# A change to a kernel

A Trainium2 kernel in raw Bass. Each change is traced through the code before it is run; then its result is given, and at the end why.

## The inputs

The reference program's inputs, by name, type and shape:

~~~text
x: float32 [64, 32, 256]
ctx_768: float32 [64, 257, 192]
L0_xattn_Wq: float32 [256, 256]
L0_xattn_bq: float32 [256]
L0_xattn_Wk: float32 [192, 256]
L0_xattn_bk: float32 [256]
L0_xattn_Wv: float32 [192, 256]
L0_xattn_bv: float32 [256]
L0_xattn_Wo: float32 [256, 256]
L0_xattn_bo: float32 [256]
L0_attn_Wq: float32 [256, 256]
L0_attn_bq: float32 [256]
L0_attn_Wk: float32 [256, 256]
L0_attn_bk: float32 [256]
L0_attn_Wv: float32 [256, 256]
L0_attn_bv: float32 [256]
L0_attn_Wo: float32 [256, 256]
L0_attn_bo: float32 [256]
L0_ffn_w_shared_in: float32 [256, 512]
L0_ffn_w_shared_out: float32 [256, 256]
L0_ffn_w1_shared: float32 [256, 512]
L0_ffn_w2: float32 [8, 256, 256]
L0_ffn_w_gate: float32 [256, 8]
L0_ffn_gate_bias: float32 [8]
~~~

## The kernel

This version passes the check below. Parts that the changes do not touch are left out, as marked.

~~~python
import concourse.bass as bass
from concourse import mybir
from contextlib import ExitStack
f32 = mybir.dt.float32
f32r = mybir.dt.float32r
ALU = mybir.AluOpType
ACT = mybir.ActivationFunctionType
AX = mybir.AxisListType
B, T, D = 64, 32, 256
S, C = 257, 192
H, HD = 16, 16
P = 128
TOK = B * T
NT = TOK // P
G = P // T
NG = B // G
HG = P // T
NHG = H // HG
DC = D // P
KT = 2
E, HID = 8, 256
# ... lines 22 to 27 left out
def perceiver_kernel(nc, x, ctx, xwq, xbq, xwk, xbk, xwv, xbv, xwo, xbo, awq, abq, awk, abk, awv, abv,
                     awo, abo, w_in, w_out, w1, w2, w_gate, gate_bias, out):
    stack = ExitStack()
    with stack:
        def sb(name, shape, dt=f32, on=stack):
            return on.enter_context(nc.sbuf_tensor(name, shape, dt))
        def sem(name, on=stack):
            return on.enter_context(nc.semaphore(name))
        pb = stack.enter_context(nc.psum_tensor("pb", [P, 8, 512], f32))
        ident = sb("ident", [P, P])
# ... lines 38 to 52 left out
        raw_in = sem("raw_in")
        ROWS = (slice(0, 64), slice(64, P))
        RAW_LOADS = 13
        def apart(eng):
            eng.nop(nofuse=True)
        cross = ExitStack()
        with cross:
            def sc(name, shape, dt=f32):
                return sb(name, shape, dt, cross)
# ... lines 62 to 70 left out
            CXl = [sc(f"CXl{k}", [P, 2, KT, P]) for k in range(2)]
            CXh = [sc(f"CXh{k}", [P, KT, 2, C - P]) for k in range(2)]
            ctx_in = [sem(f"ctx_in{k}", cross) for k in range(2)]
            ctx_v = ctx[:, 0:KT * P, :].rearrange("b (p t) c -> b p t c", t=KT)
            LOADS = 64
            def load_context(sp, n, k):
                for x in range(2):
                    src = ctx_v[n * 2 + x] if isinstance(n, int) else ctx_v[bass.ds(n * 2 + x, 1)].rearrange("a p t c -> p (a t) c")
                    sp.dma_start(CXl[k][:, x], src[:, :, 0:P]).then_inc(ctx_in[k], 16)
                    sp.dma_start(CXh[k][:, :, x], src[:, :, P:C]).then_inc(ctx_in[k], 16)
            pro = ExitStack()
            with pro:
# ... lines 83 to 103 left out
                x_in = [sem(f"x_in{b}", pro) for b in range(4)]
                wq_in, kv_in, bias_in, cl_in = (sem(n, pro) for n in ("wq_in", "kv_in", "bias_in", "cl_in"))
                consts, const_step = (sem(n, pro) for n in ("consts", "const_step"))
                stats, aggr, eps_added, rstd_ready, shift_step, xn_dve, xn_act, bq_scaled = (
                    sem(n, pro) for n in ("stats", "aggr", "eps_added", "rstd_ready", "shift_step", "xn_dve", "xn_act", "bq_scaled"))
                xt_done, xt_hi, xt_lo, q_done, q_hi, q_lo = (
                    sem(n, pro) for n in ("xt_done", "xt_hi", "xt_lo", "q_done", "q_hi", "q_lo"))
                wq_hi, wq_lo, kv_hi, kv_lo = (sem(n, pro) for n in ("wq_hi", "wq_lo", "kv_hi", "kv_lo"))
                cl_t, cl_hi, cl_lo, left_k, left_v, kl_hi, kl_lo = (
                    sem(n, pro) for n in ("cl_t", "cl_hi", "cl_lo", "left_k", "left_v", "kl_hi", "kl_lo"))
                x_v = x.rearrange("b t d -> (b t) d").rearrange("(n p) d -> p n d", p=P)
                with nc.Block() as block:
                    @block.sync
                    def _(sp):
                        sp.dma_start(X[:, 0:4, :], x_v[:, 0:4, :]).then_inc(x_in[0], 16)
                        sp.dma_start(wqraw[:], xwq.rearrange("(c p) n -> p c n", p=P)).then_inc(wq_in, 16)
                        for b in range(1, 4):
                            sp.dma_start(X[:, 4 * b:4 * b + 4, :], x_v[:, 4 * b:4 * b + 4, :]).then_inc(x_in[b], 16)
                        for k, w in enumerate((xwk, xwv)):
                            sp.dma_start(kvraw[:, k, 0, :], w[0:P, :]).then_inc(kv_in, 16)
                            sp.dma_start(kvraw[0:64, k, 1, :], w[P:C, :]).then_inc(kv_in, 16)
                            sp.dma_start(kvraw[64:P, k, 1, :], w[P:C, :]).then_inc(kv_in, 16)
                        sp.dma_start(ctxl[:], ctx[:, LAST, :]).then_inc(cl_in, 16)
# ... lines 127 to 129 left out
                    def _(pool):
# ... lines 131 to 153 left out
                        for b in range(4):
# ... lines 155 to 160 left out
                            nc.gpsimd.tensor_tensor(shift[:, t], mean_var[:, t, 0], rstd[:, t], ALU.mult).then_inc(shift_step, 1)
                            pool.wait_ge(shift_step, 2 * b + 1)
                            nc.gpsimd.tensor_scalar(shift[:, t], shift[:, t], -1.0, None, ALU.mult).then_inc(shift_step, 1)
                    @block.scalar
                    def _(act):
# ... lines 166 to 171 left out
                        def split_x(b):
                            for c in range(DC):
                                act.wait_ge(xt_done, 2 * b + c + 1)
                                nc.scalar.activation(xTh[:, c, 512 * b:512 * b + 512], pb[:, 2 * (b % 2) + c, :],
                                                     ACT.Copy).then_inc(xt_hi, 1)
# ... lines 177 to 182 left out
                        nc.scalar.activation(WQh[:], wqraw[:], ACT.Copy, scale=-SCALE).then_inc(wq_hi, 1)
# ... lines 184 to 194 left out
                        nc.scalar.activation(KVh[:], kvraw[:], ACT.Copy).then_inc(kv_hi, 1)
                        act.wait_ge(cl_t, 1)
                        nc.scalar.activation(CL[:, 0, :], pb[:, 6, 0:B], ACT.Copy)
                        nc.scalar.activation(CL[0:64, 2, :], pb[0:64, 6, B:2 * B], ACT.Copy).then_inc(cl_hi, 1)
# ... lines 199 to 209 left out
                    def _(dve):
# ... lines 211 to 225 left out
                        def split_x(b):
                            for c in range(DC):
                                dve.wait_ge(xt_hi, 2 * b + c + 1)
                                nc.vector.tensor_tensor(xTl[:, c, 512 * b:512 * b + 512], pb[:, 2 * (b % 2) + c, :],
                                                        xTh[:, c, 512 * b:512 * b + 512].bitcast(f32),
                                                        ALU.subtract).then_inc(xt_lo, 1)
                        def split_q(b):
                            for co in range(DC):
                                dve.wait_ge(q_hi, 2 * b + co + 1)
                                nc.vector.scalar_tensor_tensor(QTl[:, co, 512 * b:512 * b + 512], pb[:, 4 + co, :], bq4[:, co:co + 1],
                                                               QTh[:, co, 512 * b:512 * b + 512].bitcast(f32),
                                                               ALU.add, ALU.subtract).then_inc(q_lo, 1)
                        statistics(0)
                        dve.wait_ge(wq_hi, 1)
                        nc.vector.scalar_tensor_tensor(WQl[:], wqraw[:], -SCALE, WQh[:].bitcast(f32), ALU.mult, ALU.subtract).then_inc(wq_lo, 1)
# ... lines 241 to 246 left out
                        nc.vector.tensor_scalar(bq4[:], bq[:], -SCALE, None, ALU.mult).then_inc(bq_scaled, 1)
# ... lines 248 to 260 left out
                        nc.vector.tensor_tensor(CL[0:64, 3, :], pb[0:64, 6, B:2 * B], CL[0:64, 2, :].bitcast(f32),
                                                ALU.subtract).then_inc(cl_lo, 1)
# ... lines 263 to 275 left out
                    def _(pe):
# ... lines 277 to 306 left out
                        nc.tensor.transpose(pb[0:64, 6, B:2 * B], ctxl[:, P:C], ident[0:B, 0:B]).then_inc(cl_t, 1)
# ... lines 308 to 326 left out
            NP = B // 2
            TR = [sc(f"TR{k}", [P, 2, 3 * KT * P], f32r) for k in range(2)]
            KR = [sc(f"KR{k}", [P, DC, 2, 2, SP_], f32r) for k in range(2)]
            VR = [sc(f"VR{k}", [P, 2, KT, D]) for k in range(2)]
            QB = [sc(f"QB{k}", [P, 2, DC, HG, T], f32r) for k in range(2)]
            SC = [sc(f"SC{k}", [P, NHG, S]) for k in range(2)]
            PR = [sc(f"PR{k}", [P, NHG, S]) for k in range(2)]
            PTs = [sc(f"PTs{k}", [P, KT, NHG * P]) for k in range(2)]
            PL = sc("PL", [P, NHG, G])
            neg_max = [sc(f"neg_max{k}", [P, NHG]) for k in range(2)]
            sums = [sc(f"sums{k}", [P, NHG, 2]) for k in range(2)]
# ... lines 338 to 357 stand in the diff
            def over_pairs(eng, step):
                for j in range(2):
                    step(0, j, j)
                with eng.Fori(1, NG - 1) as i:
                    for j in range(2):
                        step(i, j, i * 2 + j)
                for j in range(2):
                    step(NG - 1, j, (NG - 1) * 2 + j)
            def before(p, n):
                return not isinstance(p, int) or p < n
            def after(p, n):
                return not isinstance(p, int) or p > n
            with nc.Block() as block:
                @block.sync
                def _(sp):
                    sp.dma_start(xwo_raw, xwo.rearrange("(c p) n -> p c n", p=P)).then_inc(wo_in, 16)
                    sp.dma_start(xbo_rows[:], xbo.rearrange("(a n) -> a n", a=1).broadcast_to([P, D])).then_inc(wo_in, 16)
                    for k, w in enumerate((awq, awk, awv, awo)):
                        sp.dma_start(aw_raw[:, k], w.rearrange("(o p) n -> p o n", p=P)).then_inc(raw_in, 16)
                    for k, w in enumerate((w_in, w1)):
                        sp.dma_start(wi_raw[:, :, k, :], w.rearrange("(c p) n -> p c n", p=P)).then_inc(raw_in, 16)
                    for row in (0, 32):
                        sp.dma_start(abo_raw[row:row + 1, :], abo.rearrange("(a n) -> a n", a=1)).then_inc(raw_in, 16)
                    with nc.allow_non_contiguous_dma(reason="biases, one element per partition"):
                        for k, b in enumerate((xbv, abq, abk, abv)):
                            sp.dma_start(bcol[:, k, :], b.rearrange("(c p) -> p c", p=P)).then_inc(raw_in, 16)
# ... lines 384 to 390 stand in the diff
                            src = w2_v[i:i + 1] if isinstance(i, int) else w2_v[bass.ds(i, 1)]
                            sp.dma_start(w2_raw(i), src.rearrange("a p n -> p a n")).then_inc(w2_in, 16)
                    over_pairs(sp, step)
                @block.gpsimd
                def _(pool):
                    for k in range(2):
                        last_i = nc.gpsimd.memset(KR[k][:, :, :, :, S:SP_].bitcast(f32), 0.0)
                    last_i.then_inc(pads, 1)
                    def queries(b, k):
                        reach(pool, s_done, (b - 1) * 2)
# ... lines 401 to 415 left out
                    def spread(i):
# ... lines 417 to 420 left out
                        nc.gpsimd.tensor_tensor(RST[:], sid, recip[:].rearrange("p g b -> p (g b)").unsqueeze(2).broadcast_to([P, NHG * G, T]),
                                                ALU.mult).then_inc(rst_ready, 1)
                        pool.wait_ge(pl_copied, i * 4 + 4)
                        nc.gpsimd.tensor_tensor(PST[:], sid, PL[:].rearrange("p g b -> p (g b)").unsqueeze(2).broadcast_to([P, NHG * G, T]),
                                                ALU.mult).then_inc(pst_ready, 1)
                    queries(0, 0)
                    last_keys(0, 0)
                    def step(i, j, p):
# ... lines 429 to 440 left out
                        if j == 1:
                            pool.wait_ge(w2_in, i * 16 + 16)
                            apart(pool)
                            raw = w2_raw(i)
                            nc.gpsimd.tensor_copy(W2h[:, bass.ds(i, 1), :], raw).then_inc(w2_hi, 1)
                            pool.wait_ge(w2_hi, i + 1)
                            apart(pool)
                            nc.gpsimd.tensor_tensor(W2l[:, bass.ds(i, 1), :], raw, W2h[:, bass.ds(i, 1), :].bitcast(f32), ALU.subtract)
                            pool.wait_ge(wo_in, 32)
                            xt = X[:, bass.ds(i, 1), :]
                            nc.gpsimd.tensor_tensor(xt, xt, xbo_rows[:].unsqueeze(1), ALU.add)
                            if isinstance(i, int) and i == 0:
                                nc.gpsimd.tensor_copy(XWOh[:], xwo_raw).then_inc(wo_hi, 1)
                                pool.wait_ge(wo_hi, 1)
                                nc.gpsimd.tensor_tensor(XWOl[:], xwo_raw, XWOh[:].bitcast(f32), ALU.subtract)
                    over_pairs(pool, step)
                    last_probabilities(B - 1, 1, 3)
# ... lines 458 to 466 stand in the diff
                        for c in range(DC):
                            nc.scalar.activation(KR[k][:, c, 0, :, 0:LAST], psK[c].rearrange("p (x n) -> p x n", x=2), ACT.Identity,
                                                 bias=bk[:, c:c + 1]).then_inc(k_hi, 1)
                    def values(n, k):
                        act.wait_ge(v_done, n + 1)
                        reach(act, pv_done, (n - 1) * 2)
                        for x in range(2):
                            last = nc.scalar.activation(VR[k][:, x].rearrange("p t n -> p (t n)"), psP[x], ACT.Copy)
                        last.then_inc(v_evac, 1)
                    def exponentials(b, k, n, par, gs):
                        for g in gs:
                            act.wait_ge(clipped, b * 4 + g + 1)
                            if g == 0:
                                reach(act, pt_done, b - 1)
                                reach(act, pl_copied, b - 1)
                            if g == 0 and k == 0:
                                reach(act, recip_done, n - 1)
                            nc.scalar.activation(PR[k][:, g, :], SC[k][:, g, :], ACT.Exp, bias=neg_max[k][:, g:g + 1], scale=-1.0,
                                                 accum_out=sums[par][:, g, k:k + 1]).then_inc(exp_done, 1)
                    def weights(b, k, kts):
                        reach(act, pv_done, b - 1)
# ... lines 488 to 496 stand in the diff
                        if after(p, 0):
                            exponentials(a - 1, 1, p - 1, 1 - j, (2, 3))
# ... lines 499 to 522 stand in the diff
                                                       KR[k][:, c, 0, :, 0:LAST].bitcast(f32), ALU.add, ALU.subtract).then_inc(k_lo, 1)
                    def clip(b, k, c):
                        dve.wait_ge(s_done, b * 2 + c + 1)
                        reach(dve, exp_done, (b - 1) * 4)
                        for r in range(2):
                            g = 2 * c + r
                            nc.vector.tensor_scalar(SC[k][:, g, :], psS[r][:, 0:S], -CLAMP, CLAMP, ALU.max, ALU.min,
                                                    accum_out=neg_max[k][:, g:g + 1]).then_inc(clipped, 1)
                    def weights(b, k):
                        reach(dve, pv_done, b - 1)
                        dve.wait_ge(pt_done, b + 1)
                        nc.vector.tensor_copy(PTs[k][:, 1, :], psP[1]).then_inc(pt_dve, 1)
                    def reciprocals(n, k, i):
                        dve.wait_ge(exp_done, n * 8 + 8)
                        if k == 0:
                            reach(dve, rst_ready, i)
                        nc.vector.reciprocal(recip[:, :, 2 * k:2 * k + 2], sums[k][:]).then_inc(recip_done, 1)
                    def finish_first(i):
                        o = psO.rearrange("p (cb e q) -> p cb e q", e=2, q=T)
# ... lines 542 to 548 stand in the diff
                    def finish_odd(i):
                        o = psO.rearrange("p (cb e q) -> p cb e q", e=2, q=T)
                        dve.wait_ge(fin_step, i * 3 + 2)
                        nc.vector.scalar_tensor_tensor(parts[0][:], o[:, :, 1, :], pair_mask[:, 1:2], parts[1][:],
# ... lines 553 to 565 stand in the diff
                        if j == 1 and after(i, 0):
                            finish_odd(i - 1)
                        if after(p, 0):
                            weights(a - 2, 0)
                        clip(a, 0, 1)
                        if after(p, 0):
# ... lines 572 to 586 stand in the diff
                    weights(B - 2, 0)
                    reciprocals(NP - 1, 1, NG)
                    weights(B - 1, 1)
                    finish_first(NG - 1)
                    finish_odd(NG - 1)
# ... lines 592 to 617 stand in the diff
                            for h in ((0, 1), (1, 0))[phase]:
                                c = h ^ phase
                                last = nc.tensor.matmul(psK[c], KV[w][ROWS[h], 0, 0, c * P:c * P + P], TR[k][ROWS[h], t, LOW],
                                                        start=(phase, m) == (0, 0), stop=False, skip_group_check=True)
                        for m, (w, t) in enumerate(PASSES):
                            for h in ((0, 1), (1, 0))[phase]:
                                c = h ^ phase
                                last = nc.tensor.matmul(psK[c][:, h * KT * P:h * KT * P + KT * P], KV[w][ROWS[h], 0, 1, c * P:c * P + P],
                                                        TR[k][ROWS[h], t, HIGH:HIGH + KT * P], start=False, stop=(phase, m) == (1, 2),
                                                        skip_group_check=True)
                        last.then_inc(k_done if phase else k_crossed, 1)
                    def value_low(k, kt, swapped):
                        for m, (w, t) in enumerate(PASSES):
                            for h in range(2):
                                x = h ^ swapped
                                o = (x * KT + kt) * P
                                last = nc.tensor.matmul(psP[x][:, D * kt:D * kt + D], TR[k][ROWS[h], t, o:o + P], KV[w][ROWS[h], 1, 0, :],
                                                        start=(swapped, kt, m) == (1, 0, 0), stop=(swapped, kt, m) == (0, KT - 1, 2),
                                                        skip_group_check=True)
                        return last
                    def value_high(k, kt):
                        for m, (w, t) in enumerate(PASSES):
                            for x in range(2):
                                o = HIGH + kt * P
                                nc.tensor.matmul(psP[x][:, D * kt:D * kt + D], TR[k][ROWS[x], t, o:o + P], KV[w][ROWS[x], 1, 1, :],
# ... lines 643 to 649 stand in the diff
                            value_low(k, 1, 1).then_inc(v_crossed, 1)
                        else:
                            pe.wait_ge(v_crossed, n + 1)
                            for kt in range(KT):
                                value_high(k, kt)
                            value_low(k, 0, 0)
                            value_low(k, 1, 0).then_inc(v_done, 1)
                    def scores(b, x, n, k, c):
                        pe.wait_ge(k_lo, n * 2 + c + 1)
# ... lines 659 to 667 left out
                    def transpose_weights(b, k, phase):
                        if phase == 0:
                            pe.wait_ge(exp_done, b * 4 + 4)
                        else:
                            pe.wait_ge(pt_crossed, b + 1)
# ... lines 673 to 678 left out
                        last.then_inc(pt_done if phase else pt_crossed, 1)
                    def weigh(k, par, j):
                        for kt in range(KT):
                            for c in range(DC):
                                o = (c * G + j) * 64
                                for jj in range(4):
                                    r = slice(32 * jj, 32 * jj + 32)
                                    last = nc.tensor.matmul(psO[r, o:o + 64], VR[par][:, k, kt, c * P + 32 * jj:c * P + 32 * jj + 32],
                                                            PTs[k][:, kt, (c * 4 + jj) * 64:(c * 4 + jj) * 64 + 64],
# ... lines 688 to 716 stand in the diff
                            pe.wait_ge(v_evac, p + 1)
                            transpose_weights(a - 2, 0, 0)
                        scores(a, 0, p, j, 1)
                        if after(p, 0):
                            transpose_weights(a - 2, 0, 1)
                        if more:
                            keys(p + 1, 1 - j, 1)
                        if after(p, 0):
                            pe.wait_ge(pt_act, p * 2 - 1)
                            pe.wait_ge(pt_dve, p * 2 - 1)
                            transpose_weights(a - 1, 1, 0)
                            if j == 1:
                                reach(pe, fin_step, i * 3)
                            weigh(0, 1 - j, 0 if j else 2)
# ... lines 731 to 748 stand in the diff
                    pe.wait_ge(v_evac, NP)
                    transpose_weights(B - 2, 0, 0)
                    transpose_weights(B - 2, 0, 1)
                    pe.wait_ge(pt_act, NP * 2 - 1)
                    pe.wait_ge(pt_dve, NP * 2 - 1)
                    transpose_weights(B - 1, 1, 0)
                    weigh(0, 1, 2)
                    transpose_weights(B - 1, 1, 1)
# ... lines 757 to 763 stand in the diff
        WGh, WGl = sb("WGh", [P, DC, E], f32r), sb("WGl", [P, DC, E], f32r)
        bias_rows = sb("bias_rows", [P, D], f32r)
        ones_row = sb("ones_row", [P, P], f32r)
        decay = sb("decay", [P, T])
        KTm = sb("KTm", [P, DC, TOK])
        V = OT[:].rearrange("p t c n -> p t (c n)")
        def split_mm(o, pairs, start=True, stop=True):
            n = len(pairs)
            for a, (lhs, rhs) in enumerate(pairs):
# ... lines 773 to 777 left out
        cols, cols_i = sb("cols", [P, E]), sb("cols_i", [P, E], mybir.dt.int32)
# ... lines 779 to 793 left out
        F = {n: sem("f_" + n) for n in names}
# ... lines 795 to 831 left out
        def exponentials(act, t):
            wait(act, "shift_ready", t + 1)
            wait(act, "prob_ready", t)
            nc.scalar.activation(expo[:], shifted[:], ACT.Exp).then_inc(F["exp_done"], 1)
# ... lines 836 to 840 left out
        def probabilities(pool, t):
            wait(pool, "prec_ready", t + 1)
            wait(pool, "probT_ready", t)
            nc.gpsimd.tensor_tensor(prob[:], expo[:], prec[:].unsqueeze(2).broadcast_to([P, H, T]),
                                    ALU.mult).then_inc(F["prob_ready"], 1)
# ... lines 846 to 852 left out
        with blk:
# ... lines 854 to 861 left out
            (o_hi, o_lo, y_done, x1_ready, st_ready, mv_ready, ve_ready, rs_ready, xn_done, tr_done, tr_hi, tr_lo,
             p_done, p_evac, bq4_ready, cols_step) = (sem("a_" + n, blk) for n in (
# ... lines 864 to 869 left out
            (ws_in, wg_in, dist_step, awt_done, wi_hi, wi_lo, aw_hi, aw_lo, s_g_hi, rows_zero) = (sem("w_" + n, blk) for n in (
                 "ws_in", "wg_in", "dist_step", "awt_done", "wi_hi", "wi_lo", "aw_hi", "aw_lo", "s_g_hi", "rows_zero"))
            with nc.Block() as block:
                @block.sync
                def _(sp):
                    sp.dma_start(ws_raw[:], w_out.rearrange("(c p) n -> p c n", p=P)).then_inc(ws_in, 16)
                    sp.dma_start(wg_raw[:], w_gate.rearrange("(c p) n -> p c n", p=P)).then_inc(wg_in, 16)
# ... lines 877 to 882 left out
                def _(act):
# ... lines 884 to 907 left out
                    for k in range(4):
                        act.wait_ge(awt_done, k + 1)
                        nc.scalar.activation(AWh[:, k], pb[:, 4 + k, :].rearrange("p (c n) -> p c n", c=DC), ACT.Copy).then_inc(aw_hi, 1)
                    for c in range(DC):
                        nc.scalar.activation(WIh[:, c], wi_raw[:, c], ACT.Copy).then_inc(wi_hi, 1)
                    def step(k, first, last):
                        if not last and not first:
                            split_o(k + 1)
                        if first:
                            act.wait_ge(ws_in, 16)
                            nc.scalar.activation(WSh[:], ws_raw[:], ACT.Copy).then_inc(s_g_hi, 1)
                            act.wait_ge(wg_in, 16)
                            nc.scalar.activation(WGh[:], wg_raw[:], ACT.Copy).then_inc(s_g_hi, 1)
                            act.wait_ge(rows_zero, 1)
                            nc.scalar.activation(bias_rows[0:1], abo_raw[0:1], ACT.Copy)
                            nc.scalar.activation(abo_hi[32:33], abo_raw[32:33], ACT.Copy).then_inc(s_g_hi, 1)
# ... lines 924 to 928 left out
                        for c in range(DC):
# ... lines 930 to 932 left out
                            nc.scalar.activation(bh[:, c, :], pb[:, 4 + c, :], ACT.Copy).then_inc(tr_hi, 1)
# ... lines 934 to 938 left out
                def _(dve):
                    dve.wait_ge(raw_in, 16 * RAW_LOADS)
                    nc.vector.tensor_scalar(bq4[:], bcol[:, 1, :], SCALE, None, ALU.mult).then_inc(bq4_ready, 1)
                    def split_o(k):
                        for c in range(DC):
                            dve.wait_ge(o_hi, k * 2 + c + 1)
                            nc.vector.scalar_tensor_tensor(ol[:, c, :].rearrange("p (t n) -> p t n", n=P), OT[:, bass.ds(k * 4, 4), c, :],
                                                           bcol[:, 0, c:c + 1], oh[:, c, :].bitcast(f32).rearrange("p (t n) -> p t n", n=P),
                                                           ALU.add, ALU.subtract).then_inc(o_lo, 1)
                    def split_in(k):
                        dve.wait_ge(aw_hi, k + 1)
                        nc.vector.tensor_tensor(AWl[:, k], pb[:, 4 + k, :].rearrange("p (c n) -> p c n", c=DC),
                                                AWh[:, k].bitcast(f32), ALU.subtract).then_inc(aw_lo, 1)
                    split_o(0)
                    def step(k, first, last):
# ... lines 954 to 970 left out
                        for t in range(4):
                            nc.vector.tensor_scalar(xnb[:, t, :].unsqueeze(1), X[:, bass.ds(k * 4 + t, 1), :], mv[:, t, 0:1],
                                                    rs[:, t:t + 1], ALU.subtract, ALU.mult).then_inc(xn_done, 1)
                        if not last:
                            split_o(k + 1)
                        for c in range(DC):
                            dve.wait_ge(tr_hi, k * 2 + c + 1)
                            nc.vector.tensor_tensor(bl[:, c, :], pb[:, 4 + c, :], bh[:, c, :].bitcast(f32),
                                                    ALU.subtract).then_inc(tr_lo, 1)
                        if first:
# ... lines 981 to 983 left out
                            nc.vector.tensor_tensor(WIl[:, 1], wi_raw[:, 1], WIh[:, 1].bitcast(f32), ALU.subtract).then_inc(wi_lo, 1)
# ... lines 985 to 1003 left out
                def _(pool):
                    def step(k, first, last):
# ... lines 1006 to 1016 left out
                        if first:
                            pool.wait_ge(wi_hi, 1)
                            pool.wait_ge(o_lo, 4)
                            nc.gpsimd.tensor_tensor(WIl[:, 0], wi_raw[:, 0], WIh[:, 0].bitcast(f32), ALU.subtract).then_inc(wi_lo, 1)
                    nc.gpsimd.memset(ones_row[:].bitcast(f32), 1.0)
                    nc.gpsimd.memset(bias_rows[:].bitcast(f32), 0.0).then_inc(rows_zero, 1)
                    nc.gpsimd.iota(ii[:], pattern=[[T, G], [1, T]], base=0, channel_multiplier=-1).then_inc(dist_step, 1)
# ... lines 1024 to 1026 left out
                    nc.gpsimd.affine_select(out=dist[1][:], in_=dist[0][:], compare_op=ALU.is_ge, fill=MASKED, base=0,
                                            pattern=[[-T, G], [-1, T]], channel_multiplier=1).then_inc(dist_step, 1)
                    pool.wait_ge(dist_step, 3)
                    nc.gpsimd.affine_select(out=dist[2][:], in_=dist[1][:], compare_op=ALU.is_ge, fill=0.0, base=0,
                                            pattern=[[-T, G], [0, T]], channel_multiplier=1).then_inc(dist_step, 1)
                    pool.wait_ge(dist_step, 4)
                    nc.gpsimd.affine_select(out=dist[3][:], in_=dist[2][:], compare_op=ALU.is_ge, fill=0.0, base=T - 1,
                                            pattern=[[T, G], [0, T]], channel_multiplier=-1).then_inc(dist_step, 1)
# ... lines 1035 to 1095 left out
        with fin:
# ... lines 1097 to 1131 left out
            with nc.Block() as block:
                @block.sync
                def _(sp):
                    out_v = out.rearrange("b t d -> (b t) d").rearrange("(n p) d -> n p d", p=P)
                    with sp.Fori(0, NT) as t:
                        sp.wait_ge(F["tile_done"], t + 1)
                        sp.dma_start(out_v[bass.ds(t, 1)].rearrange("a p n -> p a n"), X[:, bass.ds(t, 1), :]).then_inc(F["stored"], 16)
                    sp.wait_ge(F["stored"], 16 * NT)
                @block.gpsimd
                def _(pool):
# ... lines 1142 to 1155 left out
                    def step(s, par):
# ... lines 1157 to 1163 left out
                        if prepares(s) and not starts(s):
                            wait(pool, "s_done", u)
                            for c in range(DC):
                                block_keys(s + 2, par, c).then_inc(F["kb_ready"], 1)
# ... lines 1168 to 1179 left out
                def _(act):
# ... lines 1181 to 1191 left out
                    def step(s, par):
                        u = s + 1
                        if hides(s):
                            wait(act, "kt_done", s + 1)
                            wait(act, "l_done", s * 2)
                            nc.scalar.activation(gh[:], psG[:, 0:D].rearrange("p (c t) -> p c t", c=DC), ACT.Copy).then_inc(F["g_hi"], 1)
# ... lines 1198 to 1215 left out
                        if hides(s):
# ... lines 1217 to 1219 left out
                            nc.scalar.activation(HTh[par][:], psG.rearrange("p (a c t) -> p a c t", a=2, c=DC), ACT.Copy).then_inc(F["ht_hi"], 1)
# ... lines 1221 to 1226 left out
                def _(dve):
                    def accumulate(t, par, m, halves=(0, 1)):
                        xt = X[:, bass.ds(t, 1), :]
                        wait(dve, "ex_done", t * 5 + m + 1)
                        bank = 6 + (m + par) % 2
                        if m == 0:
                            wait(dve, "x2_ready", t + 1)
                            nc.vector.tensor_tensor(xt, pb[:, bank, 0:D].unsqueeze(1), xt, ALU.add).then_inc(F["acc_chain"], 1)
                            return
                        wait(dve, "gw_ready", t + 1)
                        for h in halves:
                            e = 2 * (m - 1) + h
                            wait(dve, "acc_chain", t * ACC + m + h)
                            nc.vector.scalar_tensor_tensor(xt, pb[:, bank, D * h:D * h + D].unsqueeze(1), gw[par][:, e:e + 1], xt,
                                                           ALU.mult, ALU.add).then_inc(F["acc_chain"], 1)
                    def silu_half(s, a):
                        wait(dve, "th_done", s * 2 + a + 1)
                        nc.vector.scalar_tensor_tensor(half[:, a, :], th[:, a, :], 1.0, pb[:, 4 + a, 0:HID], ALU.add, ALU.mult).then_inc(F["half_ready"], 1)
                    def hidden(s, a):
# ... lines 1246 to 1248 left out
                        nc.vector.scalar_tensor_tensor(hid[:, a, :], half[:, a, :], 0.5, pb[:, 4 + a, HID:2 * HID],
                                                       ALU.mult, ALU.mult).then_inc(F["hid_ready"], 1)
                    def step(s, par):
                        u, po = s + 1, 1 - par
                        if hides(s):
                            wait(dve, "g_hi", s + 1)
                            nc.vector.tensor_tensor(gl[:], psG[:, 0:D].rearrange("p (c t) -> p c t", c=DC), gh[:].bitcast(f32),
                                                    ALU.subtract).then_inc(F["g_lo"], 1)
# ... lines 1257 to 1270 left out
                        if hides(s):
# ... lines 1272 to 1276 left out
                            nc.vector.tensor_scalar(gprob[:], gexp[:], grec[:], None, ALU.mult).then_inc(F["gprob_ready"], 1)
# ... lines 1278 to 1341 left out
                def _(pe):
                    def experts(t, par, units):
                        wait(pe, "ht_lo", t + 1)
                        for m in units:
# ... lines 1346 to 1348 left out
                            bank = 6 + (m + par) % 2
# ... lines 1350 to 1429 left out
~~~

## The check

Each version is built for the chip and then run in the instruction-level simulator with its race detector on. The run must end, and the outputs must be finite and agree with the reference within bounds. A version can fail by a data race, a semaphore race, a deadlock, NaN or inf, wrong values, a read of memory that it has not written, or a refusal by the build. The simulator fills memory that was never written with NaN and refuses most reads of bytes that still belong to an earlier tile.

## Change 1, to the kernel above

~~~diff
--- before.py
+++ after.py
@@ -338,20 +338,22 @@
             recip = sc("recip", [P, NHG, G])
             RST, PST = sc("RST", [P, NHG * G, T]), sc("PST", [P, NHG * G, T])
             parts = [sc(f"part{k}", [P, DC * G, T]) for k in range(2)]
+            recip_rows = sc("recip_rows", [P, DC * P])
             xwo_raw = OT[:, NT - DC:NT].rearrange("p t c n -> p t (c n)")
             def w2_raw(i):
                 return OT[:, bass.ds(i, 1)].rearrange("p t c n -> p t (c n)")
             names = ("t_done", "t_hi", "t_lo", "k_done", "k_hi", "k_lo", "q_ready", "key_ready", "v_done", "v_evac",
                      "s_done", "clipped", "m_free", "exp_done", "pl_copied", "pt_done", "pt_act",
                      "pt_dve", "pv_done", "recip_done", "rst_ready", "pst_ready", "rt_done", "fin_step",
-                     "w2_in", "w2_hi", "wo_in", "wo_hi", "pads", "k_crossed", "v_crossed", "pt_crossed", "t_crossed")
+                     "w2_in", "w2_hi", "wo_in", "wo_hi", "pads", "k_crossed", "v_crossed", "pt_crossed", "m_copied")
             (t_done, t_hi, t_lo, k_done, k_hi, k_lo, q_ready, key_ready, v_done, v_evac, s_done, clipped,
              m_free, exp_done, pl_copied, pt_done, pt_act, pt_dve, pv_done, recip_done, rst_ready, pst_ready,
-             rt_done, fin_step, w2_in, w2_hi, wo_in, wo_hi, pads, k_crossed, v_crossed, pt_crossed, t_crossed) = (sem(n, cross) for n in names)
-            psK, psP, psS, psO, psM = (pb[:, 0, :], pb[:, 1, :]), (pb[:, 2, :], pb[:, 3, :]), (pb[:, 4, :], pb[:, 5, :]), pb[:, 6, :], pb[:, 7, :]
-            psT = pb[:, 0:2, 0:3 * P]
+             rt_done, fin_step, w2_in, w2_hi, wo_in, wo_hi, pads, k_crossed, v_crossed, pt_crossed, m_copied) = (sem(n, cross) for n in names)
+            psK, psP, psS, psO, psM = (pb[:, 0, :], pb[:, 1, :]), (pb[:, 2, :], pb[:, 3, :]), (pb[:, 4, :], pb[:, 5, :]), pb[:, 6, :], (pb[:, 0, 0:DC * P], pb[:, 1, 0:DC * P])
+            psT = pb[:, 7, :]
             w2_v = w2.rearrange("e (c p) n -> (e c) p n", p=P)
             LOW, HIGH = slice(0, 2 * KT * P), 2 * KT * P
+            CHANNELS = ((LOW, psT), (slice(HIGH, HIGH + KT * P), psT[:, 0:KT * P]))
             def reach(eng, s, value):
                 if not isinstance(value, int) or value > 0:
                     eng.wait_ge(s, value)
@@ -384,7 +386,7 @@
                     sp.dma_start(gate_b[:], gate_bias.rearrange("(a n) -> a n", a=1).broadcast_to([P, E])).then_inc(raw_in, 16)
                     def step(i, j, p):
                         if before(p, NP - 2):
-                            sp.wait_ge(t_done, p + 1)
+                            sp.wait_ge(t_done, p * 2 + 2)
                             load_context(sp, p + 2, j)
                         if j == 0:
                             reach(sp, w2_hi, i)
@@ -458,9 +460,14 @@
                     spread(NG - 1)
                 @block.scalar
                 def _(act):
-                    def context_hi(n, k):
-                        act.wait_ge(t_done, n + 1)
-                        nc.scalar.activation(TR[k][:, 0, :].rearrange("p (a n) -> p a n", a=2), psT, ACT.Copy).then_inc(t_hi, 1)
+                    def context_hi(n, k, part):
+                        cols, ps = CHANNELS[part]
+                        act.wait_ge(t_done, n * 2 + part + 1)
+                        nc.scalar.activation(TR[k][:, 0, cols], ps, ACT.Copy).then_inc(t_hi, 1)
+                    def reciprocal_rows(i):
+                        act.wait_ge(rt_done, i + 1)
+                        reach(act, m_free, i)
+                        nc.scalar.activation(recip_rows[:], psM[1], ACT.Copy).then_inc(m_copied, 1)
                     def keys_hi(n, k):
                         act.wait_ge(k_done, n + 1)
                         reach(act, s_done, (n - 1) * 4)
@@ -488,9 +495,11 @@
                         act.wait_ge(pt_done, b + 1)
                         for kt in kts:
                             nc.scalar.activation(PTs[k][:, kt, :], psP[kt], ACT.Copy).then_inc(pt_act, 1)
-                    context_hi(0, 0)
+                    context_hi(0, 0, 0)
+                    context_hi(0, 0, 1)
+                    context_hi(1, 1, 0)
                     keys_hi(0, 0)
-                    context_hi(1, 1)
+                    context_hi(1, 1, 1)
                     def step(i, j, p):
                         a = p * 2
                         values(p, j)
@@ -499,24 +508,28 @@
                             weights(a - 2, 0, (0,))
                         if before(p, NP - 1):
                             keys_hi(p + 1, 1 - j)
-                        exponentials(a, 0, p, j, (0,))
                         if after(p, 0):
                             weights(a - 1, 1, (0,))
-                        exponentials(a, 0, p, j, (1,))
+                        exponentials(a, 0, p, j, (0,))
                         if before(p, NP - 2):
-                            context_hi(p + 2, j)
-                        exponentials(a, 0, p, j, (2, 3))
+                            context_hi(p + 2, j, 0)
+                        exponentials(a, 0, p, j, (1, 2, 3))
+                        if before(p, NP - 2):
+                            context_hi(p + 2, j, 1)
                         exponentials(a + 1, 1, p, j, (0, 1))
+                        if j == 0 and after(i, 0):
+                            reciprocal_rows(i - 1)
                     over_pairs(act, step)
                     exponentials(B - 1, 1, NP - 1, 1, (2, 3))
                     weights(B - 2, 0, (0,))
                     weights(B - 1, 1, (0,))
+                    reciprocal_rows(NG - 1)
                 @block.vector
                 def _(dve):
-                    def context_lo(n, k):
-                        dve.wait_ge(t_hi, n + 1)
-                        nc.vector.tensor_tensor(TR[k][:, 1, :].rearrange("p (a n) -> p a n", a=2), psT,
-                                                TR[k][:, 0, :].bitcast(f32).rearrange("p (a n) -> p a n", a=2), ALU.subtract).then_inc(t_lo, 1)
+                    def context_lo(n, k, part):
+                        cols, ps = CHANNELS[part]
+                        dve.wait_ge(t_hi, n * 2 + part + 1)
+                        nc.vector.tensor_tensor(TR[k][:, 1, cols], ps, TR[k][:, 0, cols].bitcast(f32), ALU.subtract).then_inc(t_lo, 1)
                     def keys_lo(n, k, c):
                         dve.wait_ge(k_hi, n * 2 + c + 1)
                         nc.vector.scalar_tensor_tensor(KR[k][:, c, 1, :, 0:LAST], psK[c].rearrange("p (x n) -> p x n", x=2), bk[:, c:c + 1],
@@ -542,7 +555,7 @@
                         dve.wait_ge(rt_done, i + 1)
                         vl = VLT[:, :, bass.ds(i * G, G)].unsqueeze(3).broadcast_to([P, DC, G, T])
                         nc.vector.tensor_tensor(parts[0][:].rearrange("p (c b) q -> p c b q", c=DC),
-                                                psM[:, 0:DC * P].rearrange("p (c b q) -> p c b q", c=DC, b=G), vl, ALU.mult).then_inc(fin_step, 1)
+                                                psM[0].rearrange("p (c b q) -> p c b q", c=DC, b=G), vl, ALU.mult).then_inc(fin_step, 1)
                         dve.wait_ge(fin_step, i * 3 + 1)
                         nc.vector.scalar_tensor_tensor(parts[1][:], o[:, :, 0, :], pair_mask[:, 0:1], parts[0][:],
                                                        ALU.mult, ALU.add).then_inc(fin_step, 1)
@@ -553,13 +566,16 @@
                                                        ALU.mult, ALU.add).then_inc(fin_step, 1)
                     def finish_scale(i):
                         dve.wait_ge(fin_step, i * 3 + 3)
+                        dve.wait_ge(m_copied, i + 1)
                         nc.vector.tensor_tensor(OT[:, bass.ds(i, 1), :, :].rearrange("p a c t -> p (a c t)"),
-                                                parts[0][:].rearrange("p cb q -> p (cb q)"), psM[:, DC * P:2 * DC * P],
+                                                parts[0][:].rearrange("p cb q -> p (cb q)"), recip_rows[:],
                                                 ALU.mult).then_inc(m_free, 1)
-                    context_lo(0, 0)
+                    context_lo(0, 0, 0)
+                    context_lo(0, 0, 1)
+                    context_lo(1, 1, 0)
                     for c in range(DC):
                         keys_lo(0, 0, c)
-                    context_lo(1, 1)
+                    context_lo(1, 1, 1)
                     def step(i, j, p):
                         a = p * 2
                         clip(a, 0, 0)
@@ -572,15 +588,18 @@
                             reciprocals(p - 1, 1 - j, i)
                         if before(p, NP - 1):
                             keys_lo(p + 1, 1 - j, 0)
-                            keys_lo(p + 1, 1 - j, 1)
                         if after(p, 0):
                             weights(a - 1, 1)
                         clip(a + 1, 1, 0)
+                        if before(p, NP - 2):
+                            context_lo(p + 2, j, 0)
+                        if before(p, NP - 1):
+                            keys_lo(p + 1, 1 - j, 1)
                         if j == 1 and after(i, 0):
                             finish_scale(i - 1)
+                        clip(a + 1, 1, 1)
                         if before(p, NP - 2):
-                            context_lo(p + 2, j)
-                        clip(a + 1, 1, 1)
+                            context_lo(p + 2, j, 1)
                         if j == 0 and after(i, 0):
                             finish_first(i - 1)
                     over_pairs(dve, step)
@@ -592,26 +611,24 @@
                     finish_scale(NG - 1)
                 @block.tensor
                 def _(pe):
-                    def transpose_context(n, k, loads, phase):
-                        if phase == 0:
-                            pe.wait_ge(ctx_in[k], loads)
-                            reach(pe, k_lo, n * 2)
-                        else:
-                            pe.wait_ge(t_crossed, n + 1)
-                        apart(pe)
-                        tiles = [CXl[k][:, x, t, :] for x in range(2) for t in range(KT)]
-                        tiles += [CXh[k][:, t].rearrange("p x c -> p (x c)") for t in range(KT)]
-                        for m in range(3):
-                            for h in range(2):
-                                bank = h ^ phase
-                                o = psT[:, bank, m * P + 64 * h:m * P + 64 * h + 64]
-                                last = nc.tensor.transpose(o, tiles[3 * bank + m][ROWS[h]], ident[ROWS[h], ROWS[h]])
-                        last.then_inc(t_done if phase else t_crossed, 1)
+                    def transpose_low(n, k, loads):
+                        pe.wait_ge(ctx_in[k], loads)
+                        reach(pe, t_lo, n * 2)
+                        for x in range(2):
+                            for t in range(KT):
+                                o = (x * KT + t) * P
+                                last = nc.tensor.transpose(psT[:, o:o + P], CXl[k][:, x, t, :], ident[:])
+                        last.then_inc(t_done, 1)
+                    def transpose_high(n, k):
+                        pe.wait_ge(t_lo, n * 2 + 1)
+                        for t in range(KT):
+                            last = nc.tensor.transpose(psT[:, t * P:t * P + P], CXh[k][:, t].rearrange("p x c -> p (x c)"), ident[:])
+                        last.then_inc(t_done, 1)
                     PASSES = ((0, 0), (0, 1), (1, 0))
                     KV = (KVh, KVl)
                     def keys(n, k, phase):
                         if phase == 0:
-                            pe.wait_ge(t_lo, n + 1)
+                            pe.wait_ge(t_lo, n * 2 + 2)
                         else:
                             pe.wait_ge(k_crossed, n + 1)
                         for m, (w, t) in enumerate(PASSES):
@@ -643,7 +660,7 @@
                                                  start=False, stop=False, skip_group_check=True)
                     def values(n, k, phase):
                         if phase == 0:
-                            pe.wait_ge(t_lo, n + 1)
+                            pe.wait_ge(t_lo, n * 2 + 2)
                             reach(pe, pt_act, (n - 1) * 2)
                             reach(pe, pt_dve, (n - 1) * 2)
                             value_low(k, 0, 1)
@@ -688,29 +705,32 @@
                                                             start=(j, kt, c) == (0, 0, 0),
                                                             stop=(j, kt, c) == (G - 1, KT - 1, DC - 1), skip_group_check=True)
                         last.then_inc(pv_done, 1)
-                    def finish(i):
+                    def finish(i, keys_out):
                         pe.wait_ge(rst_ready, i + 1)
                         pe.wait_ge(pst_ready, i + 1)
-                        reach(pe, m_free, i)
+                        pe.wait_ge(k_lo, keys_out)
                         for m, rst in enumerate((PST, RST)):
                             for par in range(2):
-                                o = psM[ROWS[par], m * DC * P:(m + 1) * DC * P].rearrange("p (c n) -> p c n", c=DC)
+                                o = psM[m][ROWS[par], :].rearrange("p (c n) -> p c n", c=DC)
                                 rhs = rst[:].rearrange("p (c e b) q -> p e c (b q)", c=DC, e=2)[:, par]
                                 last = nc.tensor.matmul(o, head_rows[:, par, ROWS[par]], rhs, start=True, stop=True, skip_group_check=True)
                         last.then_inc(rt_done, 1)
                     pe.wait_ge(pads, 1)
-                    transpose_context(0, 0, LOADS, 0)
-                    transpose_context(0, 0, LOADS, 1)
+                    transpose_low(0, 0, LOADS)
+                    transpose_high(0, 0)
                     keys(0, 0, 0)
                     keys(0, 0, 1)
+                    transpose_low(1, 1, LOADS)
                     values(0, 0, 0)
                     values(0, 0, 1)
-                    transpose_context(1, 1, LOADS, 0)
-                    transpose_context(1, 1, LOADS, 1)
+                    transpose_high(1, 1)
                     def step(i, j, p):
                         a = p * 2
                         more = before(p, NP - 1)
                         scores(a, 0, p, j, 0)
+                        if j == 1 and after(i, 0):
+                            pe.wait_ge(fin_step, i * 3 - 2)
+                            pe.wait_ge(m_copied, i)
                         if more:
                             keys(p + 1, 1 - j, 0)
                         if after(p, 0):
@@ -731,18 +751,20 @@
                             transpose_weights(a - 1, 1, 1)
                         scores(a + 1, 1, p, j, 0)
                         if before(p, NP - 2):
-                            transpose_context(p + 2, j, i * LOADS + 2 * LOADS, 0)
+                            transpose_low(p + 2, j, i * LOADS + 2 * LOADS)
                         if after(p, 0):
                             pe.wait_ge(pt_act, p * 2)
                             pe.wait_ge(pt_dve, p * 2)
                             weigh(1, 1 - j, 1 if j else 3)
-                        if before(p, NP - 2):
-                            transpose_context(p + 2, j, i * LOADS + 2 * LOADS, 1)
+                        if isinstance(p, int) and p == 0:
+                            pe.wait_ge(v_evac, 1)
                         if more:
                             values(p + 1, 1 - j, 0)
                         scores(a + 1, 1, p, j, 1)
                         if j == 0 and after(i, 0):
-                            finish(i - 1)
+                            finish(i - 1, p * 2 + 4)
+                        if before(p, NP - 2):
+                            transpose_high(p + 2, j)
                         if more:
                             values(p + 1, 1 - j, 1)
                     over_pairs(pe, step)
@@ -757,7 +779,7 @@
                     pe.wait_ge(pt_act, NP * 2)
                     pe.wait_ge(pt_dve, NP * 2)
                     weigh(1, 1, 3)
-                    finish(NG - 1)
+                    finish(NG - 1, NP * 2)
         AWh, AWl = sb("AWh", [P, 4, DC, D], f32r), sb("AWl", [P, 4, DC, D], f32r)
         WIh, WIl = sb("WIh", [P, DC, 2, 2 * HID], f32r), sb("WIl", [P, DC, 2, 2 * HID], f32r)
         WSh, WSl = sb("WSh", [P, DC, D], f32r), sb("WSl", [P, DC, D], f32r)
~~~

### Trace

1. Hunks in the diff's order.
 - Names: adds `recip_rows` (1 KiB per partition). `t_crossed` becomes `m_copied`. `psM` moves from bank 7 to columns 0:256 of banks 0 and 1, and `psT` moves from banks 0/1 to bank 7.
 - Sync: the reload waits `t_done` 2p+2.
 - ACT: `context_hi` in two parts, new `reciprocal_rows`, reordered step.
 - DVE: `context_lo` in two parts, `finish_first` reads `psM[0]`, `finish_scale` reads `recip_rows`, reordered step.
 - PE: `transpose_low`/`transpose_high` replace the two-phase transpose. `keys` and `values` wait `t_lo` 2n+2. `finish` waits `k_lo`. New waits on `fin_step`, `m_copied` and `v_evac`.

2. Shapes. `LOW` is 0:512, one 2 KiB bank in fp32. `HIGH` is 512:768, read from `psT[:, 0:256]`. The old tile order was x,t for CXl and then two CXh tiles at 128 columns each; the new offsets (x*KT+t)*P and 512+t*P give the same TR columns. `psM[m]` has 256 columns, viewed as c=2, n=128; rhs for one `par` is c=2, b*q=4*32=128. They match. PST still goes to the half read first and RST to the reciprocal half. `recip_rows` is [P,256], like `parts[0]` flattened. ACT and DVE read PSUM in fp32 and DVE has one PSUM input, which is legal.

3. Can bank 7 be overwritten before it is read? `transpose_low(n)` does `reach(pe, t_lo, n * 2)`, so `context_lo(n-1, …, 1)` has finished. That instruction waited `t_hi` 2n, so ACT has read too. `transpose_high(n)` waits `t_lo` 2n+1, covering both readers of the low part. For n=0: 0 and 1; n=1: 2 and 3; n=31: 62 and 63. ACT waits `t_done` 2n+part+1, one increment per transpose group. Closed; PE, ACT and DVE never share the bank in flight.

4. The removed block carried `reach(pe, k_lo, n * 2)`. Does `keys(n)` still wait for readers of psK from `keys(n-1)`? It waits `t_lo` 2n+2. On DVE, `context_lo(p+2, j, 1)` comes after `keys_lo(p+1, …, 1)` in step p, so with n=p+2 that count implies `keys_lo(n-1)` is over. ACT's reads precede it through `k_hi`. For n=1 the prologue puts `context_lo(1, 1, 1)` after both `keys_lo(0, 0, c)`. For n=31 the count 64 comes from step 29, after `keys_lo(30, …, 1)`. The Trainium skill gives DVE a strict FIFO queue, so a later instruction's increment covers the earlier read. Closed.

5. The other duty of that removed wait: psP. `values(1)` overwrites banks 2/3 while ACT may still copy `values(0)`; `reach` with 0 emits nothing. The old path ordered this through `k_lo` 4. The new line `pe.wait_ge(v_evac, 1)` at p == 0 supplies it. For p=1, `values(2)` waits `pt_act` and `pt_dve` 2, from transposes that were themselves preceded by `pe.wait_ge(v_evac, p + 1)`. Closed.

6. psM now shares banks with psK.
 - Before `finish`: in step (i,0), p=2i, `finish(i - 1, p * 2 + 4)` waits `k_lo` 2p+4, meaning both `keys_lo(p+1)`. For i=1: 8, which is `keys_lo(3)`. At the end NP*2=64 is the last one.
 - After `finish`: the next psK write is `keys(p+1, …, 0)` in step (i,1), preceded by `fin_step` 3i-2 and `m_copied` i. `finish_first(i-1)` raises `fin_step` to 3(i-1)+1 = 3i-2 with the instruction that reads `psM[0]`; `reciprocal_rows(i-1)` raises `m_copied` to i. For i=1: 1 and 1; i=15: 43 and 15.
 - At p=31 there are no keys, yet the two waits stand outside `if more`, so the last `finish` also follows the previous readers. This replaces the removed `m_free` wait on PE.
 - Accumulation: `keys` starts each full 512-column bank with start=True, so bits left by `finish` are cleared. The two `par` outputs are in different quadrants.

7. `recip_rows`: ACT writes it after `reach(act, m_free, i)`, so `finish_scale(i-1)` has read it. `finish_scale(i)` waits `m_copied` i+1 before reading, and `parts[0]` still has its `fin_step` wait. Every first read has a writer.

8. Context buffers and TR. Sync reloads after `t_done` 2p+2, which is `transpose_high(p)`, the last read of CXl and CXh. PE waits `ctx_in` (i+2)*64, the right total for n=2i+j+2. `context_hi(p+2, j, 0)` rewrites TR[j] after `transpose_low(p+2)`, which follows `keys(p)` and `values(p)` of step p-1 on PE; MATMULs complete in program order by the Trainium skill. Closed.

9. Deadlock, prologue. PE: low(0), high(0) needs `t_lo` 1, keys(0) needs 2, low(1) needs 2, values(0), high(1) needs 3. ACT and DVE run parts 0, 1 and the first part of n=1 before keys, then the last part. No circle.

10. Deadlock, middle step (i,0), p=2i, a=4i. ACT's moved `weights(a - 1, 1)` needs `pt_done` a, which needs `exp_done` 4a and the copies of a-2, all earlier; it needs no exponential of a. `context_hi` part 0 needs `transpose_low`, after `scores(a + 1, 1, p, j, 0)`, which depends on `clip(a, 0, 1)`, not on ACT's later work. DVE then does `context_lo` part 0 and `keys_lo(…, 1)`; this releases `finish`, then `transpose_high`, `context_hi` part 1, `context_lo` part 1 and `finish_first`. `clip(a + 1, 1, 1)` precedes part 1 on DVE and needs only scores that PE issues before `finish`.

11. Does ACT blocked at part 1 hold up `rst_ready` or `pst_ready`? The printed `spread` needs `pl_copied` 4i for group i-1, whose exponentials (4a) are done; the pool's order in lines 429 to 440 is left out, so that part rests on unprinted text. In step (i,1), PE's new waits are met by the ends of the DVE and ACT steps (i,0), which need no later PE work. `finish_scale(i-1)` needs `m_copied` i, also from there. The tail issues `finish(NG-1)`, then both readers, then the scale. No circle found.

12. Semaphores: `t_done`, `t_hi`, `t_lo` and `m_copied` each have one incrementing engine, and every count rises by that engine's order. The number of names is unchanged. Removing `apart(pe)` leaves statically addressed transposes behind ordinary waits; the old row-tiled transposes are replaced by full 128-row ones, so no two row tiles share bank 7.

13. Weighing: the riskiest access is `finish` writing banks 0 and 1 that hold keys, closed by `pe.wait_ge(k_lo, keys_out)` before and by the `fin_step` and `m_copied` waits after. What remains is the unprinted pool order and 1 KiB of SBUF whose total cannot be formed. The forecast is a pass.

Verdict before the run: it passes the check (chance of passing: 84 in 100).

### Result

The version passed the check. It also gave the right result on a Trainium2 chip.

## Why change 1 passed

A near version failed with a data race:

~~~text
PsumBankConflict: PSUM bank conflict (core 0): DVE READ(pb) and the earlier Activation READ(pb) both use PSUM bank 0, partitions 0-31, and nothing orders them: the earlier instruction is Activation instruction #82 and engine DVE is only synchronized with Activation instructions through #79.
Prior Instruction I-985 : ACT Activation wait:S[m_free]>=R[Activation_tmp_982] out=[dt.float32@recip_rows_set:[[256, 128], [1, 256]]] in=[dt.float32@pb_set+256:[[4096, 128], [1, 256]], 0, 1, 0] func=ActivationFunctionType.Copy  update:S[m_copied]++1
[cut]
~~~

From that version to this one:

~~~diff
--- before.py
+++ after.py
@@ -350,5 +350,5 @@
              m_free, exp_done, pl_copied, pt_done, pt_act, pt_dve, pv_done, recip_done, rst_ready, pst_ready,
              rt_done, fin_step, w2_in, w2_hi, wo_in, wo_hi, pads, k_crossed, v_crossed, pt_crossed, m_copied) = (sem(n, cross) for n in names)
-            psK, psP, psS, psO, psM = (pb[:, 0, :], pb[:, 1, :]), (pb[:, 2, :], pb[:, 3, :]), (pb[:, 4, :], pb[:, 5, :]), pb[:, 6, :], pb[:, 0, :]
+            psK, psP, psS, psO, psM = (pb[:, 0, :], pb[:, 1, :]), (pb[:, 2, :], pb[:, 3, :]), (pb[:, 4, :], pb[:, 5, :]), pb[:, 6, :], (pb[:, 0, 0:DC * P], pb[:, 1, 0:DC * P])
             psT = pb[:, 7, :]
             w2_v = w2.rearrange("e (c p) n -> (e c) p n", p=P)
@@ -468,5 +468,5 @@
                         act.wait_ge(rt_done, i + 1)
                         reach(act, m_free, i)
-                        nc.scalar.activation(recip_rows[:], psM[:, DC * P:2 * DC * P], ACT.Copy).then_inc(m_copied, 1)
+                        nc.scalar.activation(recip_rows[:], psM[1], ACT.Copy).then_inc(m_copied, 1)
                     def keys_hi(n, k):
                         act.wait_ge(k_done, n + 1)
@@ -556,5 +556,5 @@
                         vl = VLT[:, :, bass.ds(i * G, G)].unsqueeze(3).broadcast_to([P, DC, G, T])
                         nc.vector.tensor_tensor(parts[0][:].rearrange("p (c b) q -> p c b q", c=DC),
-                                                psM[:, 0:DC * P].rearrange("p (c b q) -> p c b q", c=DC, b=G), vl, ALU.mult).then_inc(fin_step, 1)
+                                                psM[0].rearrange("p (c b q) -> p c b q", c=DC, b=G), vl, ALU.mult).then_inc(fin_step, 1)
                         dve.wait_ge(fin_step, i * 3 + 1)
                         nc.vector.scalar_tensor_tensor(parts[1][:], o[:, :, 0, :], pair_mask[:, 0:1], parts[0][:],
@@ -712,5 +712,5 @@
                         for m, rst in enumerate((PST, RST)):
                             for par in range(2):
-                                o = psM[ROWS[par], m * DC * P:(m + 1) * DC * P].rearrange("p (c n) -> p c n", c=DC)
+                                o = psM[m][ROWS[par], :].rearrange("p (c n) -> p c n", c=DC)
                                 rhs = rst[:].rearrange("p (c e b) q -> p e c (b q)", c=DC, e=2)[:, par]
                                 last = nc.tensor.matmul(o, head_rows[:, par, ROWS[par]], rhs, start=True, stop=True, skip_group_check=True)
~~~

The weakest place is the moment after `finish`. Its `rt_done` increment releases two readers on two engines: `finish_first` on DVE and `reciprocal_rows` on ACT both wait `rt_done, i + 1`, and nothing orders one behind the other. `finish_scale`, the first DVE instruction to wait for `m_copied`, comes later.

The line that keeps this right is `psM` as `(pb[:, 0, 0:DC * P], pb[:, 1, 0:DC * P])`: DVE reads `psM[0]` in bank 0, ACT reads `psM[1]` in bank 1.

In the near version `psM` was `pb[:, 0, :]`, with ACT reading columns 256:512 and DVE columns 0:256 of one bank. The message names ACT instruction #82, with `pb_set+256` as input and `recip_rows_set` as output, so it is the `reciprocal_rows` copy. The printed part names the DVE read only as a read of `pb`; `finish_first` is the likely partner. Disjoint columns do not help.

The rule comes from the message and from the Trainium skill's PSUM page, which agree: two engines on one bank and 32-partition quadrant at once collide, reads against reads included. By that page the near version could return wrong data on a chip (not run).

Reuse of the banks by keys is closed by `pe.wait_ge(k_lo, keys_out)` before `finish`, and by the `fin_step` and `m_copied` waits before the next `keys`.

The trace in hindsight. The forecast was right, but the trace missed the decisive risk. Step 6 closed PE's writes against the readers, and its counts recount correctly: 8 for i=1, 43 and 15 for i=15, 64 at the end. No step asked whether the two readers released by `rt_done` could meet in one bank. Step 1 placed the halves in banks 0 and 1, and no later step used that fact to separate the two readers, and step 13 named the `finish` write as riskiest.



Step 11 rested on the unprinted pool order, and step 10 on the left-out body of `scores`. The result settles, for the build and simulator, the doubts over the pool order and the SBUF space; the chip run gave the right result too.

To carry over. When a change lets two engines read PSUM results after one shared semaphore, check that their reads fall in different banks (or quadrants) or are ordered; disjoint columns of one bank are not enough.
